# Splitting the FFN weight load, scaling and transposes into two halves, the transposes placed around the epilogue's first attention steps and the last scores, with earlier query-weight preparation in the loop and a reordered epilogue on PE, ACT, DVE and SP

A Trainium2 kernel in raw Bass, reviewed for correctness before it was run.

## The reference

~~~python
import numpy as np
import jax
import jax.numpy as jnp
def _softmax(x, axis=-1):
    return jax.nn.softmax(x, axis=axis)
def _gelu(x):
    return jax.nn.gelu(x, approximate=True)
def _silu(x):
    return jax.nn.silu(x)
def _sigmoid(x):
    return jax.nn.sigmoid(x)
def _layernorm(x, axis=-1, eps=1e-05):
    m = jnp.mean(x, axis=axis, keepdims=True)
    v = jnp.var(x, axis=axis, keepdims=True)
    return (x - m) / jnp.sqrt(v + eps)
def _scatter_add(tgt, idx, src, axis=0):
    return tgt.at[idx].add(src)
def _segment_sum(src, seg, n):
    return jax.ops.segment_sum(src, seg, n)
kernel_name = 'mk_flamingo_gated_d1_seqx_r8_16f9f3'
def setup_inputs(seed: int=0):
    np.random.seed(seed)
    _w = jnp.asarray
    def _rec_inputs():
        import jax
        import jax.numpy as jnp
        _rk = jax.random.key(seed)
        x = 7.22e-05 + 1 * jax.random.normal(jax.random.fold_in(_rk, 1), (8, 128, 512), jnp.float32)
        _lenS = 128 - jax.random.randint(jax.random.fold_in(_rk, 7), (8,), 0, max(1, 128 // 4) + 1, jnp.int32)
        _lenS2 = 128 - jax.random.randint(jax.random.fold_in(_rk, 8), (8,), 0, max(1, 128 // 4) + 1, jnp.int32)
        _ctx_4096P = jax.random.normal(jax.random.fold_in(_rk, 11), (8, 16, 512), jnp.float32)
        _ctx_4096c = jax.random.dirichlet(jax.random.fold_in(_rk, 511), 0.3 * jnp.ones((16,), jnp.float32), (8, 128))
        _ctx_4096t = jnp.einsum('bsk,bkd->bsd', _ctx_4096c, _ctx_4096P)
        _ctx_4096t = _ctx_4096t * jax.lax.rsqrt(jnp.mean(jnp.square(_ctx_4096t)) + 1e-12) * 0.953939
        ctx_4096 = 4.13588e-05 + 0.999923 * (_ctx_4096t + 0.3 * jax.random.normal(jax.random.fold_in(_rk, 611), (8, 128, 512), jnp.float32))
        _validS = jnp.arange(128)[None, :] < _lenS[:, None]
        _validS2 = jnp.arange(128)[None, :] < _lenS2[:, None]
        _causal = jnp.tril(jnp.ones((128, 128), dtype=bool))
        mask_BxSxS2_bk0 = jnp.logical_not(jnp.broadcast_to(_validS2[:, None, :], (8, 128, 128)))
        _g = jax.random.normal(jax.random.fold_in(_rk, 9001), (2, 1), jnp.float32)
        _g = jnp.sign(_g) * jnp.maximum(jnp.abs(_g), 1.0) + (_g == 0) * 1.0
        g_xattn = _g[0]
        g_ffn = _g[1]
        return (x, ctx_4096, mask_BxSxS2_bk0, g_xattn, g_ffn)
    x, ctx_4096, mask_BxSxS2_bk0, g_xattn, g_ffn = _rec_inputs()
    def _L0_xattn_setup():
        import jax, jax.numpy as jnp
        import numpy as np
        B, LQ, LK, D, H, DH = (2, 128, 128, 512, 32, 128)
        EPS = 1e-05
        def _rmsnorm(x, weight):
            var = jnp.mean(jnp.square(x), axis=-1, keepdims=True)
            return x * jax.lax.rsqrt(var + EPS) * weight
        key = jax.random.key(seed)
        ks = jax.random.split(key, 8)
        scale = 0.02
        return {'hidden_states': jax.random.normal(ks[0], (B, LQ, D), jnp.float32), 'key_value_states': jax.random.normal(ks[1], (B, LK, D), jnp.float32), 'attention_mask': jax.random.randint(ks[2], (B, LQ, LK), 0, 2) > 0, 'position_bias': jax.random.normal(ks[3], (H, LQ, LK), jnp.float32), 'ln_weight': jnp.ones((D,), jnp.float32), 'w_q': jax.random.normal(ks[4], (H * DH, D), jnp.float32) * scale, 'w_k': jax.random.normal(ks[5], (H * DH, D), jnp.float32) * scale, 'w_v': jax.random.normal(ks[6], (H * DH, D), jnp.float32) * scale, 'w_out': jax.random.normal(ks[7], (D, H * DH), jnp.float32) * scale}
    _L0_xattn_all = _L0_xattn_setup()
    _L0_xattn_in = {k: v for k, v in _L0_xattn_all.items() if k in ('position_bias', 'ln_weight', 'w_q', 'w_k', 'w_v', 'w_out')}
    del _L0_xattn_all
    def _L0_ffn_setup():
        import jax, jax.numpy as jnp
        import numpy as np
        def _simulate_fp8_e4m3(w):
            return w.astype(jnp.float8_e4m3fn).astype(jnp.float32)
        key = jax.random.key(seed)
        k_x, k_w, k_s, k_b = jax.random.split(key, 4)
        B, S, D_in, D_out = (4, 256, 512, 512)
        x = jax.random.normal(k_x, (B, S, D_in), dtype=jnp.bfloat16)
        w_real = jax.random.normal(k_w, (D_out, D_in), dtype=jnp.float32) * 0.02
        weight_scale = jnp.array([0.001], dtype=jnp.float32)
        weight = _simulate_fp8_e4m3(w_real / weight_scale)
        bias = jax.random.normal(k_b, (D_out,), dtype=jnp.float32) * 0.02
        return {'x': x, 'weight': weight, 'weight_scale': weight_scale, 'bias': bias}
    _L0_ffn_all = _L0_ffn_setup()
    _L0_ffn_in = {k: v for k, v in _L0_ffn_all.items() if k in ('weight', 'weight_scale', 'bias')}
    del _L0_ffn_all
    return {'x': x, 'ctx_4096': ctx_4096, 'mask_BxSxS2_bk0': mask_BxSxS2_bk0, 'g_xattn': g_xattn, 'g_ffn': g_ffn, 'L0_xattn_position_bias': _L0_xattn_in['position_bias'], 'L0_xattn_ln_weight': _L0_xattn_in['ln_weight'], 'L0_xattn_w_q': _L0_xattn_in['w_q'], 'L0_xattn_w_k': _L0_xattn_in['w_k'], 'L0_xattn_w_v': _L0_xattn_in['w_v'], 'L0_xattn_w_out': _L0_xattn_in['w_out'], 'L0_ffn_weight': _L0_ffn_in['weight'], 'L0_ffn_weight_scale': _L0_ffn_in['weight_scale'], 'L0_ffn_bias': _L0_ffn_in['bias']}
def reference(x, ctx_4096, mask_BxSxS2_bk0, g_xattn, g_ffn, L0_xattn_position_bias, L0_xattn_ln_weight, L0_xattn_w_q, L0_xattn_w_k, L0_xattn_w_v, L0_xattn_w_out, L0_ffn_weight, L0_ffn_weight_scale, L0_ffn_bias):
    import jax
    import jax.numpy as jnp
    def _L0_xattn_ref(hidden_states, key_value_states, attention_mask, position_bias, ln_weight, w_q, w_k, w_v, w_out):
        import jax, jax.numpy as jnp
        import numpy as np
        B, LQ, LK, D, H, DH = (2, 128, 128, 512, 32, 128)
        EPS = 1e-05
        def _rmsnorm(x, weight):
            var = jnp.mean(jnp.square(x), axis=-1, keepdims=True)
            return x * jax.lax.rsqrt(var + EPS) * weight
        x = _rmsnorm(hidden_states, ln_weight)
        b, lq, _ = x.shape
        lk = key_value_states.shape[1]
        h_q = (x @ w_q.T).reshape(b, lq, H, DH)
        h_k = (key_value_states @ w_k.T).reshape(b, lk, H, DH)
        h_v = (key_value_states @ w_v.T).reshape(b, lk, H, DH)
        score = jnp.einsum('bqhd,bkhd->bhqk', h_q, h_k)
        score = score + position_bias[None]
        m = attention_mask[:, None]
        score = jnp.where(m, score, -jnp.inf)
        score = jax.nn.softmax(score, axis=-1)
        score = jnp.where(m, score, 0.0)
        attn = jnp.einsum('bhqk,bkhd->bqhd', score, h_v).reshape(b, lq, H * DH)
        out = attn @ w_out.T
        return hidden_states + out
    def _L0_ffn_ref(x, weight, weight_scale, bias):
        import jax, jax.numpy as jnp
        import numpy as np
        def _simulate_fp8_e4m3(w):
            return w.astype(jnp.float8_e4m3fn).astype(jnp.float32)
        out_dtype = x.dtype
        w_deq = (weight * weight_scale).astype(out_dtype)
        out = jnp.einsum('bsi,oi->bso', x, w_deq)
        out = out + bias.astype(out_dtype)
        return out.astype(out_dtype)
    x = x + jnp.tanh(g_xattn[0]) * _L0_xattn_ref(_layernorm(x, axis=-1), ctx_4096, mask_BxSxS2_bk0, L0_xattn_position_bias, L0_xattn_ln_weight, L0_xattn_w_q, L0_xattn_w_k, L0_xattn_w_v, L0_xattn_w_out)
    x = x + jnp.tanh(g_ffn[0]) * _L0_ffn_ref(_layernorm(x, axis=-1), L0_ffn_weight, L0_ffn_weight_scale, L0_ffn_bias)
    return x
_drawn_inputs = setup_inputs
def setup_inputs(seed=0):
    import zlib
    import numpy as np
    out = dict(_drawn_inputs(seed))
    spreads = {'L0_xattn_ln_weight': (1.0, 0.544)}
    factors = {'L0_ffn_bias': 5.963}
    for name, (base, spread) in spreads.items():
        noise = np.random.default_rng([zlib.crc32(name.encode()), seed]).standard_normal(out[name].shape)
        drawn = base * np.exp(spread * noise) if base else spread * noise
        out[name] = jnp.asarray(drawn.astype(out[name].dtype))
    for name, factor in factors.items():
        out[name] = (out[name] * factor).astype(out[name].dtype)
    return out
~~~

## The kernel before

This version passed the check below.

Parts that the change does not touch are left out, as marked.

~~~python
from contextlib import ExitStack
import concourse.bass as bass
from concourse import mybir
ALU = mybir.AluOpType
ACT = mybir.ActivationFunctionType
F32 = mybir.dt.float32
F32R = mybir.dt.float32r
BF16 = mybir.dt.bfloat16
U8 = mybir.dt.uint8
P = 128
BANKS = 8
EPS = 1e-5
MASKED = -3e38
LEAST_MAX = 1e38
LEAST_SUM = 1e-30
UNSPLIT = ("S", "A", "O", "EO", "F")
class Part:
    def __init__(self, steps, first_step, first_split):
        self.steps = steps
        self.first_step = first_step
        self.first_split = first_split
        self.index = {step: n for n, step in enumerate(steps)}
# ... lines 23 to 32 left out
def flamingo_layer(nc, x, ctx_rows, mask, g_xattn, g_ffn, pos_bias, ln_weight, w_q, w_k, w_v, w_out,
                   w_ffn, w_ffn_scale, ffn_bias, out):
    B, L, D = x.shape
    HD = w_q.shape[0]
    H = HD // P
    C = D // P
    PAIRS = H // 2
    LOOPS = PAIRS - 1
    HB = B // 2
    assert L == P and D == 4 * P and HB * P == 512
    def quarters(kind, s):
        return [(kind, s, j) for j in range(B // 2)]
    PROLOGUE = ([("CT", b) for b in range(B)] + [("K", 0, 0), ("K", 0, 1), ("V", 0), ("V", 1), ("V", 2),
                ("XT", 0), ("XT", 1), ("V", 3)] + [("XT", b) for b in range(2, B)]
                + [("Q", 0, 0), ("Q", 0, 1)] + quarters("S", 0))
    SECOND_HEAD = [("K", 1, 0), ("Q", 1, 0), ("Q", 1, 1), ("PT", 0, 0), ("PT", 0, 1), ("K", 1, 1)]
    BODY = (SECOND_HEAD + quarters("A", 0) + quarters("S", 1)
            + [("Q", 0, 0), ("Q", 0, 1), ("K", 0, 0), ("PT", 1, 0), ("K", 0, 1), ("PT", 1, 1)]
            + [("A", 1, 0), ("A", 1, 1), ("S", 0, 0), ("S", 0, 1), ("A", 1, 2), ("A", 1, 3),
               ("S", 0, 2), ("S", 0, 3)]
            + [("V", j) for j in range(B // 2)] + [("O", b) for b in range(B)])
    TAIL = [("O", 0), ("O", 1), ("O", 2), ("O", 3), ("O", 4), ("YT", 0), ("O", 5), ("YT", 1), ("F", 0),
            ("O", 6), ("YT", 2), ("F", 1), ("O", 7), ("YT", 3), ("F", 2), ("YT", 4), ("F", 3),
            ("YT", 5), ("F", 4), ("YT", 6), ("F", 5), ("YT", 7), ("F", 6), ("F", 7)]
    EPILOGUE = (SECOND_HEAD + [("TF", j) for j in range(C)] + quarters("A", 0) + quarters("S", 1)
                + [("EO", b) for b in range(6)] + [("PT", 1, 0), ("PT", 1, 1), ("EO", 6)]
                + quarters("A", 1) + [("EO", 7)] + TAIL)
    PROLOGUE_UNITS = [("TK", 0), ("TV", 0), ("TV", 1), ("TQ", 0), ("TK", 1), ("TQ", 1)]
    BODY_UNITS = [("TV", 0), ("TV", 1), ("TO", 0), ("TO", 1), ("TQ", 0), ("TK", 0), ("TK", 1), ("TQ", 1)]
    EPILOGUE_UNITS = [("TO", 0), ("TO", 1)]
    assert len(BODY) % BANKS == 0
    pro = Part(PROLOGUE, 0, 0)
    body = Part(BODY, len(PROLOGUE), pro.splits[-1])
    epi = Part(EPILOGUE, len(PROLOGUE) + LOOPS * len(BODY), pro.splits[-1] + LOOPS * body.splits[-1])
    pro_units = Part(PROLOGUE_UNITS, 0, 0)
    body_units = Part(BODY_UNITS, len(PROLOGUE_UNITS), 0)
    epi_units = Part(EPILOGUE_UNITS, len(PROLOGUE_UNITS) + LOOPS * len(BODY_UNITS), 0)
    with ExitStack() as stack:
        def sb(name, shape, dtype):
            return stack.enter_context(nc.sbuf_tensor(name, shape, dtype))
        def sem(name):
            return stack.enter_context(nc.semaphore(name))
        banks = [stack.enter_context(nc.psum_tensor(f"bank{k}", [P, 512], F32)) for k in range(BANKS)]
# ... lines 76 to 103 left out
        x_again = [raw[:, b, :] for b in range(B)]
        wf_raw = raw[:, 0:4, :]
        out_rows = [raw[:, b, :] for b in range(B)]
        attn_part = sb("attn_part", [P, 2, 2, P], F32)
# ... lines 108 to 112 left out
        bias_row = sb("bias_row", [P, D], F32)
        scale_col = sb("scale_col", [P, 1], F32)
        gates = sb("gates", [P, 2], F32)
        tanhs = sb("tanhs", [P, 2], F32)
# ... lines 117 to 129 left out
        rrms = sb("rrms", [P, B], F32)
        shift = sb("shift", [P, B], F32)
        bank_full = sem("bank_full")
        hi_ready = sem("hi_ready")
        evacuated = sem("evacuated")
        ctx_landed = [sem(f"ctx_landed{b}") for b in range(B)]
        x_landed = [sem(f"x_landed{j}") for j in range(B // 2)]
        x_again_landed = [sem(f"x_again_landed{j}") for j in range(3)]
        wq_landed = sem("wq_landed")
        wk_landed = sem("wk_landed")
        wv_landed = sem("wv_landed")
        wo_landed = sem("wo_landed")
        wf_landed = sem("wf_landed")
        pos_landed = sem("pos_landed")
        mask_landed = sem("mask_landed")
        ln_landed = sem("ln_landed")
        bias_landed = sem("bias_landed")
        scale_landed = sem("scale_landed")
        gates_landed = sem("gates_landed")
        out_landed = sem("out_landed")
        ident_zeroed = sem("ident_zeroed")
        ident_ready = sem("ident_ready")
        mask_ready = sem("mask_ready")
        tanh_ready = sem("tanh_ready")
        bias_ready = sem("bias_ready")
# ... lines 155 to 172 left out
        ln_rows_ready = sem("ln_rows_ready")
        x_used = sem("x_used")
        wf_scaled = sem("wf_scaled")
        gated_bias_ready = sem("gated_bias_ready")
        norm_ready = sem("norm_ready")
# ... lines 178 to 182 left out
        pos_pairs = pos_bias.rearrange("(g s) q k -> g q s k", s=2)
        wf_rows = w_ffn.rearrange("(c p) d -> p c d", p=P)
        def target(part, step):
            kind, n = step[0], step[1]
# ... lines 187 to 218 left out
        def _(sp):
# ... lines 220 to 247 left out
            sp.dma_start(bias_row[:, :], ffn_bias.partition_broadcast(P)).then_inc(bias_landed, 16)
            sp.dma_start(scale_col[:, :], w_ffn_scale.partition_broadcast(P)).then_inc(scale_landed, 16)
            load_o(0)
            sp.wait_ge(w_transposed, pro_units.done(("TV", 1)))
            load_v(1)
            sp.wait_ge(w_transposed, pro_units.done(("TQ", 1)))
            load_q(1)
            load_k(1)
            with sp.Fori(0, LOOPS - 1) as i:
                sp.wait_ge(w_transposed, body_units.done(("TV", 1), i))
                load_v(i + 2)
                sp.wait_ge(w_transposed, body_units.done(("TO", 1), i))
                load_o(i + 1)
                sp.wait_ge(bias_ready, 2 * i + 2)
                sp.dma_start(pos[:, :, :], pos_pairs[i + 1]).then_inc(pos_landed, 16)
                sp.wait_ge(w_transposed, body_units.done(("TK", 1), i))
                load_k(i + 2)
                sp.wait_ge(w_transposed, body_units.done(("TQ", 1), i))
                load_q(i + 2)
            last = LOOPS - 1
            sp.wait_ge(w_transposed, body_units.done(("TV", 1), last))
            sp.dma_start(raw[:, 4:6, :], x[4:6].rearrange("b p d -> p b d")).then_inc(x_again_landed[1], 16)
            sp.wait_ge(w_transposed, body_units.done(("TO", 1), last))
            load_o(PAIRS - 1)
            sp.wait_ge(bias_ready, H - 2)
            sp.dma_start(pos[:, :, :], pos_pairs[PAIRS - 1]).then_inc(pos_landed, 16)
            sp.wait_ge(w_transposed, body_units.done(("TQ", 1), last))
            sp.dma_start(raw[:, 0:4, :], x[0:4].rearrange("b p d -> p b d")).then_inc(x_again_landed[0], 16)
            sp.wait_ge(w_transposed, epi_units.done(("TO", 1)))
            sp.dma_start(raw[:, 6:8, :], x[6:8].rearrange("b p d -> p b d")).then_inc(x_again_landed[2], 16)
            sp.wait_ge(x_used, 4)
            sp.dma_start(wf_raw, wf_rows).then_inc(wf_landed, 16)
            for b in range(B):
                sp.wait_ge(evacuated, epi.done(("F", b)))
                sp.dma_start(out[b], out_rows[b]).then_inc(out_landed, 16)
            sp.wait_ge(out_landed, 16 * B)
        @block.gpsimd
        def _(pool):
            nc.gpsimd.memset(ident[:, :], 0.0).then_inc(ident_zeroed, 1)
            pool.wait_ge(ident_zeroed, 1)
            nc.gpsimd.affine_select(out=ident[:, :], in_=ident[:, :], compare_op=ALU.not_equal, fill=1.0,
                                    base=0, pattern=[[-1, P]], channel_multiplier=1).then_inc(ident_ready, 1)
            def add_bias_and_mask(s, landed, scores_read):
                pool.wait_ge(pos_landed, landed)
                pool.wait_ge(evacuated, scores_read)
                nc.gpsimd.tensor_tensor(biases, mask_add[:, :, :],
                                        pos[:, s, :].unsqueeze(1).to_broadcast([P, B, P]),
                                        ALU.add).then_inc(bias_ready, 1)
            def normalize_probs(head):
                for half in range(2):
                    pool.wait_ge(recips_ready, 2 * head + half + 1)
                    part = probs[:, half * HB:(half + 1) * HB, :]
                    factor = recips[:, half * HB:(half + 1) * HB].unsqueeze(2).to_broadcast([P, HB, P])
                    nc.gpsimd.tensor_tensor(part, part, factor, ALU.mult).then_inc(probs_ready, 1)
            def weight_lo(units, unit, i=0):
                _, flat, hi, lo = weight_unit(units, unit)
                pool.wait_ge(w_hi_ready, units.done(unit, i))
                nc.gpsimd.tensor_tensor(lo, flat, hi.bitcast(F32), ALU.subtract).then_inc(w_ready, 1)
            def attention_lo(head, s):
                for j in range(B // 2):
                    hi, lo = attn_slot(s, j)
                    pool.wait_ge(attn_hi_ready, 4 * head + j + 1)
                    nc.gpsimd.tensor_tensor(lo, attn_sum[:, j, :, :], hi.bitcast(F32),
                                            ALU.subtract).then_inc(attn_ready, 1)
            for unit in (("TK", 0), ("TV", 0), ("TV", 1), ("TQ", 0)):
                weight_lo(pro_units, unit)
            pool.wait_ge(mask_ready, 1)
            pool.wait_ge(bank_full, pro.done(("CT", 7)))
            add_bias_and_mask(0, 16, pro.done(("CT", 0)))
            weight_lo(pro_units, ("TK", 1))
            weight_lo(pro_units, ("TQ", 1))
            normalize_probs(0)
            with pool.Fori(0, LOOPS) as i:
                for unit in (("TV", 0), ("TV", 1), ("TO", 0), ("TO", 1)):
                    weight_lo(body_units, unit, i)
                add_bias_and_mask(1, 16 * i + 16, body.first_step + i * len(BODY))
                weight_lo(body_units, ("TQ", 0), i)
                weight_lo(body_units, ("TK", 0), i)
                attention_lo(2 * i, 0)
                normalize_probs(2 * i + 1)
                add_bias_and_mask(0, 16 * i + 32, body.done(("S", 1, 3), i))
                attention_lo(2 * i + 1, 1)
                normalize_probs(2 * i + 2)
                weight_lo(body_units, ("TK", 1), i)
                weight_lo(body_units, ("TQ", 1), i)
            weight_lo(epi_units, ("TO", 0))
            weight_lo(epi_units, ("TO", 1))
            add_bias_and_mask(1, 16 * PAIRS, epi.first_step)
            pool.wait_ge(scale_landed, 16)
            pool.wait_ge(wf_landed, 16)
            nc.gpsimd.tensor_tensor(wf_raw, wf_raw, scale_col[:, 0:1].unsqueeze(2).to_broadcast([P, 4, D]),
                                    ALU.mult).then_inc(wf_scaled, 1)
            attention_lo(H - 2, 0)
            normalize_probs(H - 1)
            attention_lo(H - 1, 1)
            pool.wait_ge(tanh_ready, 1)
            pool.wait_ge(bias_landed, 16)
            nc.gpsimd.tensor_tensor(bias_row[:, :], bias_row[:, :],
                                    tanhs[:, 1:2].to_broadcast([P, D]), ALU.mult).then_inc(gated_bias_ready, 1)
            pool.wait_ge(gated_bias_ready, 1)
            for b in range(B):
                pool.wait_ge(evacuated, epi.done(("O", b)))
                nc.gpsimd.tensor_tensor(out_rows[b], acc[:, b, :], bias_row[:, :],
                                        ALU.add).then_inc(out_base_ready, 1)
        @block.scalar
        def _(act):
            act.wait_ge(ident_ready, 1)
            nc.scalar.activation(sqrt_dummy[:, :], ident[:, 0:1], ACT.Sqrt)
            def split_hi(part, step, i=0):
                hi, _, bank = target(part, step)
                act.wait_ge(bank_full, part.done(step, i))
# ... lines 359 to 399 left out
            for b in range(B):
                split_hi(pro, ("CT", b))
                if b == 3:
                    weight_hi(pro_units, ("TK", 0))
            weight_hi(pro_units, ("TV", 0))
            weight_hi(pro_units, ("TV", 1))
            split_hi(pro, ("K", 0, 0))
            split_hi(pro, ("K", 0, 1))
            sqrts(0)
            split_hi(pro, ("V", 0))
            normalize_x(0)
            normalize_x(1)
            sqrts(1)
            normalize_x(2)
            normalize_x(3)
            split_hi(pro, ("V", 1))
            split_hi(pro, ("V", 2))
            split_hi(pro, ("XT", 0))
            normalize_x(4)
            split_hi(pro, ("XT", 1))
            normalize_x(5)
            split_hi(pro, ("V", 3))
            split_hi(pro, ("XT", 2))
            normalize_x(6)
            weight_hi(pro_units, ("TQ", 0))
            split_hi(pro, ("XT", 3))
            normalize_x(7)
            for b in range(4, B):
                split_hi(pro, ("XT", b))
            weight_hi(pro_units, ("TK", 1), pro.done(("K", 0, 1)))
            split_hi(pro, ("Q", 0, 0))
            weight_hi(pro_units, ("TQ", 1), pro.done(("Q", 0, 1)))
            split_hi(pro, ("Q", 0, 1))
            act.wait_ge(gates_landed, 32)
            nc.scalar.activation(tanhs[:, :], gates[:, :], ACT.Tanh).then_inc(tanh_ready, 1)
            exps(0)
            with act.Fori(0, LOOPS) as i:
                before = body.first_step + i * len(BODY)
                weight_hi(body_units, ("TV", 0), before - B, i)
                weight_hi(body_units, ("TV", 1), before - B, i)
                split_hi(body, ("K", 1, 0), i)
                weight_hi(body_units, ("TO", 0), before, i)
                split_hi(body, ("Q", 1, 0), i)
                weight_hi(body_units, ("TO", 1), before, i)
                for step in (("Q", 1, 1), ("PT", 0, 0), ("PT", 0, 1)):
                    split_hi(body, step, i)
                weight_hi(body_units, ("TQ", 0), body.done(("Q", 1, 1), i), i)
                split_hi(body, ("K", 1, 1), i)
                weight_hi(body_units, ("TK", 0), body.done(("K", 1, 1), i), i)
                attention(body, 0, i)
                exps(2 * i + 1)
                for step in (("Q", 0, 0), ("Q", 0, 1), ("K", 0, 0), ("PT", 1, 0), ("K", 0, 1), ("PT", 1, 1)):
                    split_hi(body, step, i)
                attention(body, 1, i)
                exps(2 * i + 2)
                for j in range(3):
                    split_hi(body, ("V", j), i)
                weight_hi(body_units, ("TK", 1), body.done(("K", 0, 1), i), i)
                split_hi(body, ("V", 3), i)
                weight_hi(body_units, ("TQ", 1), body.done(("Q", 0, 1), i), i)
            weight_hi(epi_units, ("TO", 0), epi.first_step)
            split_hi(epi, ("K", 1, 0))
            weight_hi(epi_units, ("TO", 1), epi.first_step)
            for step in (("Q", 1, 0), ("Q", 1, 1), ("PT", 0, 0), ("PT", 0, 1), ("K", 1, 1)):
                split_hi(epi, step)
            for j in range(C):
                split_hi(epi, ("TF", j))
            attention(epi, 0, 0)
            exps(H - 1)
            split_hi(epi, ("PT", 1, 0))
            split_hi(epi, ("PT", 1, 1))
            attention(epi, 1, 0)
            def tail_std(b):
                act.wait_ge(var_ready, 5 + b)
                nc.scalar.activation(std[:, b:b + 1], var_eps[:, b:b + 1], ACT.Sqrt).then_inc(std_ready, 1)
            def tail_rows(b):
                act.wait_ge(norm_ready, b + 1)
                nc.scalar.activation(rows[:, b % 2, :], acc[:, b, :], ACT.Identity,
                                     scale=rstd[:, b:b + 1], bias=shift[:, b:b + 1]).then_inc(y_ready, 1)
            for b in range(2):
                tail_std(b)
                tail_rows(b)
            for b in range(B):
                split_hi(epi, ("YT", b))
                if b + 2 < B:
                    tail_std(b + 2)
                    tail_rows(b + 2)
        @block.tensor
        def _(pe):
# ... lines 489 to 502 left out
            def project(part, step, i, *operands):
                kind, _, half = step
                w, rows_T = (wqT, xT) if kind == "Q" else (wkT, ctxT)
                pe.wait_ge(evacuated, part.fillable(step, *operands, i=i))
                products(banks[part.bank(step)][:, :],
                         [(both(w, lambda t: t[:, c, :]),
                           both(rows_T, lambda t: t[:, c, half * 512:(half + 1) * 512]))
                          for c in range(C)]).then_inc(bank_full, 1)
            def values(part, j, i, *operands):
                step = ("V", j)
                pe.wait_ge(evacuated, part.fillable(step, *operands, i=i))
                for b in (2 * j, 2 * j + 1):
                    last = products(banks[part.bank(step)][:, (b % 2) * 2 * P:(b % 2 + 1) * 2 * P],
# ... lines 516 to 521 left out
            def scores(part, s, j, i, *operands):
                step = ("S", s, j)
                pe.wait_ge(evacuated, part.fillable(step, *operands, i=i))
                for b in (2 * j, 2 * j + 1):
                    last = two_pass(banks[part.bank(step)][:, (b % 2) * 2 * P:(b % 2 + 1) * 2 * P],
# ... lines 527 to 529 left out
            def transpose_probs(part, s, half, i, head):
                step = ("PT", s, half)
                pe.wait_ge(evacuated, part.fillable(step, i=i))
                pe.wait_ge(probs_ready, 2 * head + half + 1)
                transpose_chunks(banks[part.bank(step)],
                                 lambda c: probs[:, half * HB + c, :], HB).then_inc(bank_full, 1)
            def attend(part, s, j, i):
                step = ("A", s, j)
                near = [("PT", s, j // 2)] if part.index[step] - part.index[("PT", s, j // 2)] < BANKS else []
                pe.wait_ge(evacuated, part.fillable(step, *near, i=i))
                for b in (2 * j, 2 * j + 1):
                    last = two_pass(banks[part.bank(step)][:, (b % 2) * 2 * P:(b % 2 + 1) * 2 * P],
# ... lines 542 to 544 left out
            def project_out(part, step, heads, i, *operands):
                b = step[1]
                pe.wait_ge(evacuated, part.fillable(step, *operands, i=i))
                products(banks[part.bank(step)][:, :],
                         [(both(attnT, lambda t: t[:, s, b * P:(b + 1) * P]),
                           both(woT, lambda t: t[:, s, :])) for s in heads]).then_inc(bank_full, 1)
            pe.wait_ge(ident_ready, 1)
            for b in range(B):
                pe.wait_ge(ctx_landed[b], 16)
                transpose_chunks(banks[pro.bank(("CT", b))],
                                 lambda c: ctx_tile[b][:, c * P:(c + 1) * P]).then_inc(bank_full, 1)
            pe.wait_ge(w_ready, pro_units.done(("TK", 0)))
            project(pro, ("K", 0, 0), 0, ("CT", 3))
            project(pro, ("K", 0, 1), 0, ("CT", 7))
            pe.wait_ge(w_ready, pro_units.done(("TV", 1)))
            def transpose_x(b):
                pe.wait_ge(evacuated, pro.fillable(("XT", b)))
                pe.wait_ge(ln_rows_ready, b + 1)
                transpose_chunks(banks[pro.bank(("XT", b))],
                                 lambda c: rows[:, b % 2, c * P:(c + 1) * P]).then_inc(bank_full, 1)
            for step in PROLOGUE[PROLOGUE.index(("V", 0)):PROLOGUE.index(("Q", 0, 0))]:
                if step[0] == "V":
                    values(pro, step[1], 0)
                else:
                    transpose_x(step[1])
            pe.wait_ge(w_ready, pro_units.done(("TQ", 0)))
            project(pro, ("Q", 0, 0), 0, ("XT", 3))
            project(pro, ("Q", 0, 1), 0, ("XT", 7))
            for j in range(B // 2):
                scores(pro, 0, j, 0, ("Q", 0, j // 2))
            with pe.Fori(0, LOOPS) as i:
                pe.wait_ge(w_ready, body_units.first_step - 1 + i * len(BODY_UNITS))
                project(body, ("K", 1, 0), i)
                pe.wait_ge(w_ready, body_units.first_step + i * len(BODY_UNITS))
                project(body, ("Q", 1, 0), i)
                project(body, ("Q", 1, 1), i)
# ... lines 581 to 585 left out
                for j in range(B // 2):
                    scores(body, 1, j, i, *([("K", 1, 1)] if j == 2 else []))
                pe.wait_ge(w_ready, body_units.done(("TQ", 0), i))
                project(body, ("Q", 0, 0), i)
                project(body, ("Q", 0, 1), i)
                pe.wait_ge(w_ready, body_units.done(("TK", 0), i))
                project(body, ("K", 0, 0), i)
                transpose_probs(body, 1, 0, i, 2 * i + 1)
# ... lines 594 to 604 left out
                    values(body, j, i)
                for b in range(B):
                    if b % 2 == 0:
                        pe.wait_ge(attn_ready, 4 * (2 * i + 1) + b // 2 + 1)
                    project_out(body, ("O", b), (0, 1), i)
            pe.wait_ge(w_ready, epi_units.first_step)
            project(epi, ("K", 1, 0), 0)
            project(epi, ("Q", 1, 0), 0)
            project(epi, ("Q", 1, 1), 0)
            transpose_probs(epi, 0, 0, 0, H - 2)
            transpose_probs(epi, 0, 1, 0, H - 2)
            project(epi, ("K", 1, 1), 0)
            pe.wait_ge(wf_scaled, 1)
            for j in range(C):
                pe.wait_ge(evacuated, epi.fillable(("TF", j)))
                transpose_chunks(banks[epi.bank(("TF", j))],
                                 lambda c: wf_raw[:, j, c * P:(c + 1) * P]).then_inc(bank_full, 1)
            for j in range(B // 2):
                attend(epi, 0, j, 0)
            for j in range(B // 2):
                scores(epi, 1, j, 0, *([("K", 1, 1)] if j == 2 else []))
            pe.wait_ge(w_ready, epi_units.done(("TO", 1)))
            pe.wait_ge(attn_ready, 4 * (H - 1))
            for b in range(6):
                project_out(epi, ("EO", b), (0,), 0)
            transpose_probs(epi, 1, 0, 0, H - 1)
            transpose_probs(epi, 1, 1, 0, H - 1)
            project_out(epi, ("EO", 6), (0,), 0)
            for j in range(B // 2):
                attend(epi, 1, j, 0)
            project_out(epi, ("EO", 7), (0,), 0)
            for kind, b in TAIL:
                step = (kind, b)
                if kind == "O":
                    pe.wait_ge(attn_ready, 4 * (H - 1) + b // 2 + 1)
                    project_out(epi, step, (1,), 0)
                elif kind == "YT":
                    pe.wait_ge(evacuated, epi.fillable(step))
                    pe.wait_ge(y_ready, b + 1)
                    transpose_chunks(banks[epi.bank(step)],
                                     lambda c: rows[:, b % 2, c * P:(c + 1) * P]).then_inc(bank_full, 1)
                else:
                    pe.wait_ge(evacuated, epi.fillable(step, ("YT", b)))
                    products(banks[epi.bank(step)][:, :],
                             [(both(ctxT, lambda t: t[:, c, b * P:(b + 1) * P]),
                               both(wfT, lambda t: t[:, c, :])) for c in range(C)]).then_inc(bank_full, 1)
        @block.vector
        def _(dve):
# ... lines 653 to 661 left out
            def transpose_weights(units, unit, landed, i=0):
                source, flat, _, _ = weight_unit(units, unit)
                dve.wait_ge({"TQ": wq_landed, "TK": wk_landed, "TV": wv_landed, "TO": wo_landed}[unit[0]], landed)
                if units is not pro_units or units.index[unit] >= 2:
                    dve.wait_ge(w_ready, units.done(unit, i) - 2)
# ... lines 667 to 691 left out
            def sum_attention(part, s, j, i, head):
# ... lines 693 to 695 left out
                nc.vector.tensor_tensor(attn_sum[:, j, :, :], blocks(part, ("A", s, j))[0],
                                        attn_part[:, j % 2, :, :], ALU.add).then_inc(evacuated, 1)
            def invert_sums(head, half):
                cols = slice(half * HB, (half + 1) * HB)
                dve.wait_ge(exps_ready, 2 * head + half + 1)
# ... lines 701 to 728 left out
            def norm_factors(half):
# ... lines 730 to 733 left out
                nc.vector.scalar_tensor_tensor(out=shift[:, cols], in0=mean, scalar=-1.0, in1=rstd[:, cols],
                                               op0=ALU.mult, op1=ALU.mult).then_inc(x_norm_ready, 1)
                chained(nc.vector.tensor_tensor(rms[:, cols], var, rstd[:, cols], ALU.mult))
                chained(nc.vector.tensor_tensor(hvar[:, cols], rms[:, cols], rstd[:, cols], ALU.mult))
# ... lines 738 to 742 left out
            def weigh_rows(b):
# ... lines 744 to 746 left out
                nc.vector.scalar_tensor_tensor(out=rows[:, b % 2, :], in0=acc[:, b, :],
                                               scalar=rrms[:, b:b + 1], in1=ln_row[:, :],
                                               op0=ALU.mult, op1=ALU.mult).then_inc(ln_rows_ready, 1)
            split_lo(pro, ("K", 0, 0))
            row_stats(0)
# ... lines 752 to 774 left out
            weigh_rows(3)
            transpose_weights(pro_units, ("TQ", 0), 64)
            split_lo(pro, ("V", 3))
            split_lo(pro, ("XT", 2))
# ... lines 779 to 786 left out
            nc.vector.tensor_scalar(mask_add[:, :, :], mask_u8[:, :, :], -MASKED, MASKED,
                                    ALU.mult, ALU.add).then_inc(mask_ready, 1)
            split_lo(pro, ("XT", 6))
            split_lo(pro, ("XT", 7))
            transpose_weights(pro_units, ("TK", 1), 64)
            split_lo(pro, ("Q", 0, 0))
            transpose_weights(pro_units, ("TQ", 1), 64)
            split_lo(pro, ("Q", 0, 1))
            add_half, maximum = score_steps(pro, 0, 0, 0)
            for half in range(2):
                add_half(half)
                maximum(half)
            invert_sums(0, 0)
            invert_sums(0, 1)
            with dve.Fori(0, LOOPS) as i:
                transpose_weights(body_units, ("TV", 0), 64 * i + 128, i)
                transpose_weights(body_units, ("TV", 1), 64 * i + 128, i)
                split_lo(body, ("K", 1, 0), i)
                transpose_weights(body_units, ("TO", 0), 128 * i + 128, i)
                split_lo(body, ("Q", 1, 0), i)
                transpose_weights(body_units, ("TO", 1), 128 * i + 128, i)
                for step in (("Q", 1, 1), ("PT", 0, 0), ("PT", 0, 1)):
                    split_lo(body, step, i)
                transpose_weights(body_units, ("TQ", 0), 64 * i + 128, i)
                split_lo(body, ("K", 1, 1), i)
                transpose_weights(body_units, ("TK", 0), 64 * i + 128, i)
                for j in range(B // 2):
                    sum_attention(body, 0, j, i, 2 * i)
                add_half, maximum = score_steps(body, 1, i, 2 * i + 1)
                for half in range(2):
                    add_half(half)
                    maximum(half)
                invert_sums(2 * i + 1, 0)
                invert_sums(2 * i + 1, 1)
                for step in (("Q", 0, 0), ("Q", 0, 1), ("K", 0, 0), ("PT", 1, 0), ("K", 0, 1), ("PT", 1, 1)):
                    split_lo(body, step, i)
                add_half, maximum = score_steps(body, 0, i, 2 * i + 2)
# ... lines 824 to 830 left out
                maximum(1)
                invert_sums(2 * i + 2, 0)
                invert_sums(2 * i + 2, 1)
                for j in range(3):
                    split_lo(body, ("V", j), i)
                transpose_weights(body_units, ("TK", 1), 64 * i + 128, i)
                split_lo(body, ("V", 3), i)
                transpose_weights(body_units, ("TQ", 1), 64 * i + 128, i)
                for b in range(B):
                    accumulate(body, ("O", b), i)
            def start_x1(b):
                nc.vector.scalar_tensor_tensor(out=acc[:, b, :], in0=acc[:, b, :], scalar=tanhs[:, 0:1],
                                               in1=x_again[b], op0=ALU.mult, op1=ALU.add).then_inc(x_used, 1)
            transpose_weights(epi_units, ("TO", 0), 128 * PAIRS)
            dve.wait_ge(tanh_ready, 1)
            dve.wait_ge(evacuated, epi.first_step)
            dve.wait_ge(x_again_landed[0], 16)
            for b in range(4):
                start_x1(b)
            split_lo(epi, ("K", 1, 0))
            transpose_weights(epi_units, ("TO", 1), 128 * PAIRS)
            dve.wait_ge(x_again_landed[1], 16)
            start_x1(4)
            start_x1(5)
            for step in (("Q", 1, 0), ("Q", 1, 1), ("PT", 0, 0), ("PT", 0, 1)):
                split_lo(epi, step)
            dve.wait_ge(x_again_landed[2], 16)
            start_x1(6)
            start_x1(7)
            split_lo(epi, ("K", 1, 1))
            for j in range(C):
                split_lo(epi, ("TF", j))
            for j in range(B // 2):
                sum_attention(epi, 0, j, 0, H - 2)
            add_half, maximum = score_steps(epi, 1, 0, H - 1)
            for half in range(2):
                add_half(half)
                maximum(half)
            def add_gated(step):
                b = step[1]
                dve.wait_ge(bank_full, epi.done(step))
                if step == ("O", b):
                    dve.wait_ge(evacuated, epi.done(("EO", b)))
                else:
                    dve.wait_ge(x_used, b + 1)
                nc.vector.scalar_tensor_tensor(out=acc[:, b, :], in0=banks[epi.bank(step)][:, :],
                                               scalar=tanhs[:, 0:1], in1=acc[:, b, :],
                                               op0=ALU.mult, op1=ALU.add).then_inc(evacuated, 1)
            add_gated(("EO", 0))
            invert_sums(H - 1, 0)
            add_gated(("EO", 1))
            add_gated(("EO", 2))
            invert_sums(H - 1, 1)
            for b in range(3, 6):
                add_gated(("EO", b))
            split_lo(epi, ("PT", 1, 0))
            split_lo(epi, ("PT", 1, 1))
            add_gated(("EO", 6))
            for j in range(B // 2):
                sum_attention(epi, 1, j, 0, H - 1)
            add_gated(("EO", 7))
            def tail_stats(b):
                dve.wait_ge(evacuated, epi.done(("O", b)))
                chained(nc.vector.bn_stats(stats[:, b, :], acc[:, b, :]))
                chained(nc.vector.bn_aggr(mean_var[:, b, :], stats[:, b, :]))
                nc.vector.tensor_scalar_add(var_eps[:, b:b + 1], mean_var[:, b, 1:2], EPS).then_inc(var_ready, 1)
            def tail_norm(b):
                dve.wait_ge(std_ready, 5 + b)
                chained(nc.vector.reciprocal(rstd[:, b:b + 1], std[:, b:b + 1]))
                nc.vector.scalar_tensor_tensor(out=shift[:, b:b + 1], in0=mean_var[:, b, 0:1], scalar=-1.0,
                                               in1=rstd[:, b:b + 1], op0=ALU.mult,
                                               op1=ALU.mult).then_inc(norm_ready, 1)
            def finish(b):
                step = ("F", b)
                dve.wait_ge(out_base_ready, b + 1)
                dve.wait_ge(bank_full, epi.done(step))
                nc.vector.scalar_tensor_tensor(out=out_rows[b], in0=banks[epi.bank(step)][:, :],
                                               scalar=tanhs[:, 1:2], in1=out_rows[b],
                                               op0=ALU.mult, op1=ALU.add).then_inc(evacuated, 1)
            stats_after = {("O", 0): 0, ("O", 1): 1, ("YT", 0): 2, ("YT", 1): 3, ("YT", 2): 4,
                           ("YT", 3): 5, ("YT", 4): 6, ("YT", 5): 7}
# ... lines 912 to 924 left out
_INS = ['x', 'ctx_4096', 'mask_BxSxS2_bk0', 'g_xattn', 'g_ffn', 'L0_xattn_position_bias',
        'L0_xattn_ln_weight', 'L0_xattn_w_q', 'L0_xattn_w_k', 'L0_xattn_w_v', 'L0_xattn_w_out',
        'L0_ffn_weight', 'L0_ffn_weight_scale', 'L0_ffn_bias']
def kernel(**inputs):
# ... lines 929 to 934 left out
    for name in _INS:
        a = _np.ascontiguousarray(inputs[name])
        arrays[f"in_{name}"] = a
        args.append(nc.dram_tensor(f"in_{name}", a.shape, _mybir.dt.from_np(a.dtype), kind="ExternalInput").ap())
    shape = _np.shape(inputs['x'])
    args.append(nc.dram_tensor("out_0", shape, _mybir.dt.float32, kind="ExternalOutput").ap())
# ... lines 941 to 944 left out
~~~

## The change

The change takes work off the critical path around the end of the main loop. The FFN weight is loaded, scaled and transposed in two halves: the first half keeps its place before the epilogue's attention steps, and the second moves behind the last scores, while softmax is being prepared. In the loop, the next pair's `("TQ", 0)` weights are transposed and split straight after `("Q", 1, 1)`, and Pool finishes their low part before the bias addition. The epilogue also frees `raw[:, 0:4]` sooner by running `start_x1` before the output-weight transpose, and it inverts the softmax sums earlier so that probability normalisation starts sooner.

~~~diff
--- before.py
+++ after.py
@@ -53,10 +53,10 @@
             + [("V", j) for j in range(B // 2)] + [("O", b) for b in range(B)])
     TAIL = [("O", 0), ("O", 1), ("O", 2), ("O", 3), ("O", 4), ("YT", 0), ("O", 5), ("YT", 1), ("F", 0),
             ("O", 6), ("YT", 2), ("F", 1), ("O", 7), ("YT", 3), ("F", 2), ("YT", 4), ("F", 3),
             ("YT", 5), ("F", 4), ("YT", 6), ("F", 5), ("YT", 7), ("F", 6), ("F", 7)]
-    EPILOGUE = (SECOND_HEAD + [("TF", j) for j in range(C)] + quarters("A", 0) + quarters("S", 1)
-                + [("EO", b) for b in range(6)] + [("PT", 1, 0), ("PT", 1, 1), ("EO", 6)]
+    EPILOGUE = (SECOND_HEAD + [("TF", 0), ("TF", 1)] + quarters("A", 0) + quarters("S", 1)
+                + [("TF", 2), ("TF", 3)] + [("EO", b) for b in range(6)] + [("PT", 1, 0), ("PT", 1, 1), ("EO", 6)]
                 + quarters("A", 1) + [("EO", 7)] + TAIL)
     PROLOGUE_UNITS = [("TK", 0), ("TV", 0), ("TV", 1), ("TQ", 0), ("TK", 1), ("TQ", 1)]
     BODY_UNITS = [("TV", 0), ("TV", 1), ("TO", 0), ("TO", 1), ("TQ", 0), ("TK", 0), ("TK", 1), ("TQ", 1)]
     EPILOGUE_UNITS = [("TO", 0), ("TO", 1)]
@@ -138,9 +138,9 @@
         wq_landed = sem("wq_landed")
         wk_landed = sem("wk_landed")
         wv_landed = sem("wv_landed")
         wo_landed = sem("wo_landed")
-        wf_landed = sem("wf_landed")
+        wf_landed = [sem(f"wf_landed{h}") for h in range(2)]
         pos_landed = sem("pos_landed")
         mask_landed = sem("mask_landed")
         ln_landed = sem("ln_landed")
         bias_landed = sem("bias_landed")
@@ -272,12 +272,13 @@
             sp.wait_ge(bias_ready, H - 2)
             sp.dma_start(pos[:, :, :], pos_pairs[PAIRS - 1]).then_inc(pos_landed, 16)
             sp.wait_ge(w_transposed, body_units.done(("TQ", 1), last))
             sp.dma_start(raw[:, 0:4, :], x[0:4].rearrange("b p d -> p b d")).then_inc(x_again_landed[0], 16)
+            for h in range(2):
+                sp.wait_ge(x_used, 2 * h + 2)
+                sp.dma_start(wf_raw[:, 2 * h:2 * h + 2, :], wf_rows[:, 2 * h:2 * h + 2, :]).then_inc(wf_landed[h], 16)
             sp.wait_ge(w_transposed, epi_units.done(("TO", 1)))
             sp.dma_start(raw[:, 6:8, :], x[6:8].rearrange("b p d -> p b d")).then_inc(x_again_landed[2], 16)
-            sp.wait_ge(x_used, 4)
-            sp.dma_start(wf_raw, wf_rows).then_inc(wf_landed, 16)
             for b in range(B):
                 sp.wait_ge(evacuated, epi.done(("F", b)))
                 sp.dma_start(out[b], out_rows[b]).then_inc(out_landed, 16)
             sp.wait_ge(out_landed, 16 * B)
@@ -319,10 +320,10 @@
             normalize_probs(0)
             with pool.Fori(0, LOOPS) as i:
                 for unit in (("TV", 0), ("TV", 1), ("TO", 0), ("TO", 1)):
                     weight_lo(body_units, unit, i)
+                weight_lo(body_units, ("TQ", 0), i)
                 add_bias_and_mask(1, 16 * i + 16, body.first_step + i * len(BODY))
-                weight_lo(body_units, ("TQ", 0), i)
                 weight_lo(body_units, ("TK", 0), i)
                 attention_lo(2 * i, 0)
                 normalize_probs(2 * i + 1)
                 add_bias_and_mask(0, 16 * i + 32, body.done(("S", 1, 3), i))
@@ -333,11 +334,13 @@
             weight_lo(epi_units, ("TO", 0))
             weight_lo(epi_units, ("TO", 1))
             add_bias_and_mask(1, 16 * PAIRS, epi.first_step)
             pool.wait_ge(scale_landed, 16)
-            pool.wait_ge(wf_landed, 16)
-            nc.gpsimd.tensor_tensor(wf_raw, wf_raw, scale_col[:, 0:1].unsqueeze(2).to_broadcast([P, 4, D]),
-                                    ALU.mult).then_inc(wf_scaled, 1)
+            for h in range(2):
+                pool.wait_ge(wf_landed[h], 16)
+                nc.gpsimd.tensor_tensor(wf_raw[:, 2 * h:2 * h + 2, :], wf_raw[:, 2 * h:2 * h + 2, :],
+                                        scale_col[:, 0:1].unsqueeze(2).to_broadcast([P, 2, D]),
+                                        ALU.mult).then_inc(wf_scaled, 1)
             attention_lo(H - 2, 0)
             normalize_probs(H - 1)
             attention_lo(H - 1, 1)
             pool.wait_ge(tanh_ready, 1)
@@ -440,11 +443,12 @@
                 split_hi(body, ("K", 1, 0), i)
                 weight_hi(body_units, ("TO", 0), before, i)
                 split_hi(body, ("Q", 1, 0), i)
                 weight_hi(body_units, ("TO", 1), before, i)
-                for step in (("Q", 1, 1), ("PT", 0, 0), ("PT", 0, 1)):
-                    split_hi(body, step, i)
+                split_hi(body, ("Q", 1, 1), i)
                 weight_hi(body_units, ("TQ", 0), body.done(("Q", 1, 1), i), i)
+                split_hi(body, ("PT", 0, 0), i)
+                split_hi(body, ("PT", 0, 1), i)
                 split_hi(body, ("K", 1, 1), i)
                 weight_hi(body_units, ("TK", 0), body.done(("K", 1, 1), i), i)
                 attention(body, 0, i)
                 exps(2 * i + 1)
@@ -461,11 +465,13 @@
             split_hi(epi, ("K", 1, 0))
             weight_hi(epi_units, ("TO", 1), epi.first_step)
             for step in (("Q", 1, 0), ("Q", 1, 1), ("PT", 0, 0), ("PT", 0, 1), ("K", 1, 1)):
                 split_hi(epi, step)
-            for j in range(C):
-                split_hi(epi, ("TF", j))
+            split_hi(epi, ("TF", 0))
+            split_hi(epi, ("TF", 1))
             attention(epi, 0, 0)
+            split_hi(epi, ("TF", 2))
+            split_hi(epi, ("TF", 3))
             exps(H - 1)
             split_hi(epi, ("PT", 1, 0))
             split_hi(epi, ("PT", 1, 1))
             attention(epi, 1, 0)
@@ -613,17 +619,22 @@
             project(epi, ("Q", 1, 1), 0)
             transpose_probs(epi, 0, 0, 0, H - 2)
             transpose_probs(epi, 0, 1, 0, H - 2)
             project(epi, ("K", 1, 1), 0)
-            pe.wait_ge(wf_scaled, 1)
-            for j in range(C):
+            def transpose_ffn(j):
                 pe.wait_ge(evacuated, epi.fillable(("TF", j)))
                 transpose_chunks(banks[epi.bank(("TF", j))],
                                  lambda c: wf_raw[:, j, c * P:(c + 1) * P]).then_inc(bank_full, 1)
+            for j in range(2):
+                pe.wait_ge(wf_scaled, 1)
+                transpose_ffn(j)
             for j in range(B // 2):
                 attend(epi, 0, j, 0)
             for j in range(B // 2):
                 scores(epi, 1, j, 0, *([("K", 1, 1)] if j == 2 else []))
+            pe.wait_ge(wf_scaled, 2)
+            for j in range(2, C):
+                transpose_ffn(j)
             pe.wait_ge(w_ready, epi_units.done(("TO", 1)))
             pe.wait_ge(attn_ready, 4 * (H - 1))
             for b in range(6):
                 project_out(epi, ("EO", b), (0,), 0)
@@ -804,11 +815,12 @@
                 split_lo(body, ("K", 1, 0), i)
                 transpose_weights(body_units, ("TO", 0), 128 * i + 128, i)
                 split_lo(body, ("Q", 1, 0), i)
                 transpose_weights(body_units, ("TO", 1), 128 * i + 128, i)
-                for step in (("Q", 1, 1), ("PT", 0, 0), ("PT", 0, 1)):
-                    split_lo(body, step, i)
+                split_lo(body, ("Q", 1, 1), i)
                 transpose_weights(body_units, ("TQ", 0), 64 * i + 128, i)
+                split_lo(body, ("PT", 0, 0), i)
+                split_lo(body, ("PT", 0, 1), i)
                 split_lo(body, ("K", 1, 1), i)
                 transpose_weights(body_units, ("TK", 0), 64 * i + 128, i)
                 for j in range(B // 2):
                     sum_attention(body, 0, j, i, 2 * i)
@@ -840,14 +852,14 @@
                     accumulate(body, ("O", b), i)
             def start_x1(b):
                 nc.vector.scalar_tensor_tensor(out=acc[:, b, :], in0=acc[:, b, :], scalar=tanhs[:, 0:1],
                                                in1=x_again[b], op0=ALU.mult, op1=ALU.add).then_inc(x_used, 1)
-            transpose_weights(epi_units, ("TO", 0), 128 * PAIRS)
             dve.wait_ge(tanh_ready, 1)
             dve.wait_ge(evacuated, epi.first_step)
             dve.wait_ge(x_again_landed[0], 16)
             for b in range(4):
                 start_x1(b)
+            transpose_weights(epi_units, ("TO", 0), 128 * PAIRS)
             split_lo(epi, ("K", 1, 0))
             transpose_weights(epi_units, ("TO", 1), 128 * PAIRS)
             dve.wait_ge(x_again_landed[1], 16)
             start_x1(4)
@@ -857,10 +869,10 @@
             dve.wait_ge(x_again_landed[2], 16)
             start_x1(6)
             start_x1(7)
             split_lo(epi, ("K", 1, 1))
-            for j in range(C):
-                split_lo(epi, ("TF", j))
+            split_lo(epi, ("TF", 0))
+            split_lo(epi, ("TF", 1))
             for j in range(B // 2):
                 sum_attention(epi, 0, j, 0, H - 2)
             add_half, maximum = score_steps(epi, 1, 0, H - 1)
             for half in range(2):
@@ -875,13 +887,15 @@
                     dve.wait_ge(x_used, b + 1)
                 nc.vector.scalar_tensor_tensor(out=acc[:, b, :], in0=banks[epi.bank(step)][:, :],
                                                scalar=tanhs[:, 0:1], in1=acc[:, b, :],
                                                op0=ALU.mult, op1=ALU.add).then_inc(evacuated, 1)
+            split_lo(epi, ("TF", 2))
+            split_lo(epi, ("TF", 3))
+            invert_sums(H - 1, 0)
             add_gated(("EO", 0))
-            invert_sums(H - 1, 0)
+            invert_sums(H - 1, 1)
             add_gated(("EO", 1))
             add_gated(("EO", 2))
-            invert_sums(H - 1, 1)
             for b in range(3, 6):
                 add_gated(("EO", b))
             split_lo(epi, ("PT", 1, 0))
             split_lo(epi, ("PT", 1, 1))
~~~

## The check

The check is the build for the chip, then a run in the instruction-level simulator with its race detector on. The run must end, and the outputs must be finite and agree with the reference within bounds. The ways it can end:

A. it passes
B. a data race: two accesses to the same memory (SBUF, PSUM or DRAM) that nothing orders, a PSUM bank conflict among them
C. a semaphore race: a wait that different increments can meet, or an increment or clear that is not ordered with a wait and can change what the wait sees
D. deadlock or hang: instructions wait on each other for ever, whether the build finds the cycle, the simulator stops, or the run times out
E. NaN or inf turns up in an output or on the way
F. wrong values: finite, but they differ from the reference by more than the check allows
G. a read of memory that was never written or still holds another tile's data, or an access out of bounds
H. the build refuses the kernel: no space, an operand or instruction that the hardware rules do not allow, or a check of the builder such as low-precision accumulation
I. the chip stops the program with an error

## The review, before the run

The riskiest point is step order, because `evacuated`, `bank_full` and `hi_ready` are plain counts. The new EPILOGUE indices are K10 0, Q10 1, Q11 2, PT00 3, PT01 4, K11 5, TF0–1 6–7, A0 8–11, S1 12–15, TF2–3 16–17, and EO0 18. From EO0 on, every index is as before.

- PE issues K11, TF0, TF1, four `attend`, four `scores`, TF2, TF3, then EO. This matches.
- ACT splits K11, TF0, TF1, runs `attention(epi, 0, 0)`, then splits TF2, TF3 and later PT10. The split subsequence matches.
- DVE runs `split_lo` TF0/TF1, the A0 sums, the S1 halves, `split_lo` TF2/TF3, then EO0. This matches.

**PSUM banks and operand waits** (reuse distance 8).
- A0,0 to A0,3 are now 5, 6, 6 and 7 steps from their PT step, so `near` adds the PT wait for all four.
- S1,0 at 12 needs step 4 evacuated, which covers K10, Q10 and Q11. S1,2 at 14 needs step 6 and also names K11.
- TF2 reuses A0,0's bank, TF3 reuses A0,1's, and PT10 at 24 reuses TF2's. Each waits through `fillable`.

**`raw[:, 0:4]`.**
- The x load is covered by `x_again_landed[0]`, and DVE waits for it before `start_x1(0..3)`.
- SP waits `x_used` 2 before overwriting chunks 0–1, and 4 before chunks 2–3. DVE increments in order, so those counts mean exactly those chunks have been read.
- Each half has its own `wf_landed[h]`, so two DMAs in flight cannot fill one count.
- Pool scales half h after `wf_landed[h]`. PE reads j=0,1 after `wf_scaled` 1 and j=2,3 after 2.
- DMA, Pool and PE may overlap in time, but only on disjoint chunks.
- The next writer is Pool's `out_rows`, behind `epi.done(("O", b))`, which comes after all TF steps.

**Deadlock, epilogue.**
- `start_x1(0..3)` now precedes `("TO", 0)`. It needs the x load, which SP issues after the last body `("TQ", 1)`, already past on DVE.
- SP's `x_used` waits need only those `start_x1` calls. Its next wait, epilogue `("TO", 1)`, comes later on DVE, and `x_again_landed[2]` is awaited after that transpose.
- Pool reaches scaling after TO0/TO1 low parts and the bias add. None of these waits on TF.
- ACT's TF2 split precedes `exps(H - 1)`. TF2 needs S1 issued and A0,0 evacuated. DVE finishes the maxima before waiting for TF2's high part.
- Both `invert_sums` calls need only `exps`, which need the finished maxima. EO0–EO5 lie within the free banks.

**Deadlock and hazards, body.**
- After `split_lo` of Q11, DVE transposes TQ0. That waits for `load_q(i + 1)`, issued at the end of the previous SP trip or before the loop, and for `w_ready` through TO0.
- ACT writes the high part only after `body.done(("Q", 1, 1), i)`, so no projection still reads `wqT`. Pool's low part follows `w_hi_ready`.
- Unit order TV, TV, TO, TO, TQ, TK, TK, TQ is unchanged on all engines, so `w_ready` counts and the two-unit reuse distance hold.
- `add_bias_and_mask(1, …)` moves after TQ0's low part. Nothing before that needs the new biases, and SP reloads `pos` on `bias_ready` itself.

**Aliasing.** The `wfT` allocation is not shown. TF2/TF3 are now written later than in the passing version, and their first reader is F, far behind, so any alias that was safe stays safe.

**Shapes and numerics.** The `[P, 2, D]` broadcast and the slices agree. The arithmetic per element is unchanged.

The least trusted place is the unseen bodies of `attention` and `exps`, should one carry a fixed step distance. The visible helpers derive distances from `index`, and the body already places A0 directly after SECOND_HEAD.

Chances: A 91%, B 3%, C 1%, D 3%, E 0.3%, F 1%, G 0.3%, H 0.3%, I 0.1%.

Forecast: A

## The result

The version passed the check.

## Which parts matter

Each of these was run through the same check:

- the change without its part at lines 617 to 626 (from `pe.wait_ge(wf_scaled, 1)`) of the kernel before: deadlocked ("DeadlockException: Deadlock detected! / simulate(): machine quiescent with 57 timeline(s) still parked — deadlock: /   core 0 I-1709: parked on DeviceAcquire { device: Engine { engine: PE, component: WAIT_STAGE }, role: OTHER, parts: DeviceParts { mask: 65535, mode: 0 } }")

## Why

The version passed, and one left-out run shows how tightly the epilogue is coupled.

**Step order across engines.** `evacuated` and `bank_full` are plain counts, so PE, ACT and DVE must walk EPILOGUE in the order the list gives. The new list is K10 0, Q10 1, Q11 2, PT00 3, PT01 4, K11 5, TF0–TF1 6–7, A0 8–11, S1 12–15, TF2–TF3 16–17, EO0 18. PE runs two `transpose_ffn` calls, the `attend` and `scores` loops, then `for j in range(2, C)`. ACT places the TF2/TF3 splits after `attention(epi, 0, 0)`. DVE places them after the score halves. All three agree.

**What the left-out run shows.** Without the PE part, PE keeps the old code: one `pe.wait_ge(wf_scaled, 1)`, then TF0 to TF3, then the attention loop. The list still puts TF2 at index 16.
- With eight banks, PE's `epi.fillable(("TF", j))` for TF2 needs step 8, A0,0, evacuated.
- DVE evacuates A0,0 in `sum_attention(epi, 0, j, 0, H - 2)`, which needs A0,0's bank filled.
- PE fills that bank in the `attend` loop, which in that code comes after TF2.

So PE at TF2 waits for DVE, and DVE waits for a PE instruction behind TF2. The run reported a deadlock with I-1709 parked on acquiring PE's wait stage. The text does not say which line I-1709 is; that PE stops at TF2 is inferred from the step walk above. That variant would also have let TF2 read chunk 2 after only the first scaling. The deadlock was reported instead.

**Operand waits that moved.** A0 now stands 5, 6, 6 and 7 steps after its PT step; before the change it was 7, 8, 8 and 9. The test `part.index[step] - part.index[("PT", s, j // 2)] < BANKS` recomputes this, so all four `attend` calls now take the PT wait, which A0,0 alone took before. A hard-coded rule from the old distances would have kept the wait at A0,0, which also covers A0,1 behind it on PE, but could have let A0,2 and A0,3 read the second half's transposed probabilities too early (not run).

**The shared `raw[:, 0:4]`.** SP waits `x_used` at 2 and then 4, and `start_x1` runs in order on DVE, so each half is overwritten only after its x rows were read. Each half has its own `wf_landed[h]`, Pool scales the half behind that wait, and PE waits `wf_scaled` 1 for chunks 0–1 and 2 for chunks 2–3. Where DMA, Pool and PE overlap, they touch different chunks. With one shared semaphore and waits of 16 and 32, increments of both DMAs could have met the first wait (not run).

**SP and DVE order.** On SP the two `x_used` waits precede the wait for epilogue `("TO", 1)`. On DVE `start_x1(0..3)` precedes both TO transposes, and `x_again_landed[2]` is awaited after them. No wait on either side points backwards.

**Loop reorder.** On ACT `weight_hi(body_units, ("TQ", 0), body.done(("Q", 1, 1), i), i)` follows `split_hi` of Q11, and on DVE the TQ0 transpose follows `split_lo` of Q11. The count `body.done(("Q", 1, 1), i)` holds the overwrite of the weights back until that projection is done. The prologue places `weight_hi` of `("TQ", 1)` with `pro.done(("Q", 0, 1))` ahead of `split_hi` of that same step, so the wait does not need the split; the body of `weight_hi` is not shown. The weight-unit order is unchanged, so the `w_ready` counts keep their meaning. Moving TQ0's low part ahead of the bias addition on Pool closes no cycle: `load_q` for that trip was issued earlier.

**Not settled.** Only the PE part was left out in a run. Whether the DVE, ACT, Pool or loop parts are each needed was not run. Neither was any timing gain.

## On a chip

The pass says nothing about speed on a chip. `start_x1` reads two SBUF tensors on VectorE while Pool also runs `tensor_tensor` on SBUF, and the Trainium skill's SBUF page says such a pair contends for an exclusive port and one side blocks fully. Whether the reorder still gains time there rests on nothing shown.

## The review in hindsight

The forecast was right. The step that decided it was renumbering the epilogue and walking the list against each engine: "PE issues K11, TF0, TF1, four `attend`, four `scores`, TF2, TF3, then EO. This matches."

The left-out run confirms that PE's order in this walk matters, since the same list with the old PE order deadlocks. The bank line "TF3 reuses A0,1's" and its neighbour for TF2 hold the ingredient: TF2 can be filled only after A0,0 is evacuated, so it must follow A0,0 on PE.

The `near` recomputation, the `x_used` counts and the two landing semaphores were also closed with numbers that the code bears out. The distrust of the bodies of `attention` and `exps` was reasonable, and the pass removes it for this version.

## What to carry to other kernels

When a step moves in a list that numbers PSUM banks, renumber the whole list and walk every engine's code against it. An engine left in the old order can wait for the evacuation of a bank that only its own later instruction fills, as the left-out run showed.
